# A change to a kernel

A Trainium2 kernel in Tile. Each change is traced through the code before it is run; then its result is given, and at the end why.

## The inputs

From the reference program:

~~~python
kernel_name = 'mk_gnn_preln_d1_gnn_r8_674e66'
~~~

The reference program's inputs, by name, type and shape:

~~~text
x: float32 [6250, 128]
src: int32 [200000]
dst: int32 [200000]
edge_attr_4: float32 [200000, 4]
L0_gnn_t_emb: float32 [512]
L0_gnn_c1_w1: float32 [260, 128]
L0_gnn_c1_b1: float32 [128]
L0_gnn_c1_g: float32 [128]
L0_gnn_c1_bt: float32 [128]
L0_gnn_c1_w2: float32 [128, 128]
L0_gnn_c1_b2: float32 [128]
L0_gnn_c2_w1: float32 [260, 128]
L0_gnn_c2_b1: float32 [128]
L0_gnn_c2_g: float32 [128]
L0_gnn_c2_bt: float32 [128]
L0_gnn_c2_w2: float32 [128, 128]
L0_gnn_c2_b2: float32 [128]
L0_gnn_tm_w: float32 [512, 128]
L0_gnn_tm_b: float32 [128]
L0_gnn_n1_g: float32 [128]
L0_gnn_n1_b: float32 [128]
L0_gnn_n2_g: float32 [128]
L0_gnn_n2_b: float32 [128]
L0_gnn_qw: float32 [128, 128]
L0_gnn_qb: float32 [128]
L0_gnn_kw: float32 [128, 128]
L0_gnn_kb: float32 [128]
L0_gnn_vw: float32 [128, 128]
L0_gnn_vb: float32 [128]
L0_gnn_ew: float32 [4, 8]
L0_gnn_eb: float32 [8]
L0_gnn_ow: float32 [128, 128]
L0_gnn_ob: float32 [128]
L0_gnn_an_g: float32 [128]
L0_gnn_an_b: float32 [128]
~~~

## The kernel

This version passes the check below. Parts that the changes do not touch are left out, as marked.

~~~python
from contextlib import ExitStack
import concourse.bass as bass
import concourse.tile as tile
from concourse import mybir, bass_isa
from concourse.masks import make_identity
from concourse._compat import with_exitstack
FP = mybir.dt.float32
BF = mybir.dt.bfloat16
I32 = mybir.dt.int32
AF = mybir.ActivationFunctionType
ALU = mybir.AluOpType
AX = mybir.AxisListType
DVE = mybir.EngineType.DVE
SP = mybir.EngineType.SP
PSUM = bass.MemoryType.PSUM
DRAM = bass.MemoryType.DRAM
P = 128
D = 128
H = 8
HD = 16
NT = 8
CH = NT * P
# ... lines 23 to 28 stand in the diff
KW = WN + KE
DB = D + H
PITCH = D + 4
VK = H * (HD + 1)
KV = 2 * D
# ... lines 34 to 37 left out
def kernel_body(ctx: ExitStack, tc: tile.TileContext, x, src, dst, eat, w, out):
    nc = tc.nc
    N = x.shape[0]
    EW = src.shape[1]
    NCH = EW // NT
    E = EW * P
    NW = -(-N // P)
    FULL = N // P
    TAIL = N - FULL * P
# ... lines 47 to 52 stand in the diff
    make_identity(nc, ident)
    iota_i = const.tile([P, P], I32, name="iota_i")
    nc.gpsimd.iota(iota_i, pattern=[[1, P]], base=0, channel_multiplier=0)
    iota_pi = const.tile([P, 1], I32, name="iota_pi")
    nc.gpsimd.iota(iota_pi, pattern=[[1, 1]], base=0, channel_multiplier=1)
    iota_j = const.tile([P, P], FP, name="iota_j")
    iota_p = const.tile([P, 1], FP, name="iota_p")
    eps_t = const.tile([P, 1], FP, name="eps_t")
    nc.vector.memset(eps_t, EPS)
    nc.vector.tensor_copy(iota_j, iota_i)
    nc.vector.tensor_copy(iota_p, iota_pi)
# ... lines 64 to 70 stand in the diff
    def centre(pool, t, n):
        mean = pool.tile([P, 2 * H], FP, name="mean")
        np_ = t.shape[0]
        nc.vector.tensor_reduce(mean[:np_, :n], t.rearrange("p (g c) -> p g c", c=HD), AX.X, ALU.add)
        nc.vector.scalar_tensor_tensor(
            t.rearrange("p (g c) -> p g c", c=HD), mean[:np_, :n, None].to_broadcast([np_, n, HD]),
            -1.0 / HD, t.rearrange("p (g c) -> p g c", c=HD), ALU.mult, ALU.add)
    rows = {}
    def load_row(queue, name):
        v = w[name]
        rows[name] = const.tile([P, D], FP, name=f"r_{name}")
        queue.dma_start(
            out=rows[name], in_=bass.AP(tensor=v.tensor, offset=v.offset, ap=[[0, P], [1, D]]))
    def attribute_rows(pool, i):
        t = pool.tile([5, D], FP, name="wcb")
        nc.sync.dma_start(out=t[0:4, :], in_=w[f"c{i}_w1"][2 * D:2 * D + 4, :])
        nc.sync.dma_start(out=t[4:5, :], in_=w[f"c{i}_b1"][None, :])
# ... lines 88 to 103 stand in the diff
    wc_d = {i: dram.tile([KE, D], FP, name=f"wc_d{i}") for i in (1, 2)}
    web_d = dram.tile([KE, DB], FP, name="web_d")
    dwl_d = dram.tile([P, EW], FP, name="dwl_d")
    dmod_d = dram.tile([P, EW], FP, name="dmod_d")
    rel_d = dram.tile([EW, P], FP, name="rel_d")
    nbs_d = dram.tile([EW, P], BF, name="nbs_d")
    nbe_d = dram.tile([EW, P], BF, name="nbe_d")
    dm0 = const.tile([P, EW], BF, name="dm0")
    ef = const.tile([P, EW], BF, name="ef")
    mask = const.tile([P, 2, NCH], FP, name="mask")
    nm2 = const.tile([P, 2, NCH], FP, name="nm2")
    lo_i = const.tile([P, NCH], I32, name="lo_i")
    w0_i = const.tile([P, NCH], I32, name="w0_i")
# ... lines 117 to 166 stand in the diff
        for i in range(-(-m // P)):
            n = min(P, m - i * P)
            nc.tensor.transpose(ps[:n, i, :], t[:, k + i * P:k + i * P + n], ident)
        if full:
            nc.scalar.activation(sb[:, :full, :], ps[:, :full, :], AF.Copy, scale=scale)
            queue.dma_start(
                out=d_[k:k + full * P, :].rearrange("(i q) p -> q i p", q=P), in_=sb[:, :full, :])
# ... lines 174 to 183 stand in the diff
            tc.tile_pool(name="ps_o", bufs=4, space=PSUM) as pso:
        A = h0
        if TAIL:
            nc.vector.memset(A[:, FULL, :], 0.0)
        d_i = pp.tile([P, EW], I32, name="d_i")
        prev_i = pp.tile([P, EW], I32, name="prev_i")
        step = 8
# ... lines 191 to 233 left out
            tp = pst.tile([P, 4, P], FP, name="tp")
# ... lines 235 to 249 left out
        tmp = pp.tile([P, EW], FP, name="tmp")
# ... lines 251 to 259 left out
        for a, (m, tT) in keep.items():
# ... lines 261 to 280 left out
            to_rows(rel, rel_d, 1.0, pst.tile([P, 4, P], FP, name="tp"), rp.tile([P, 4, P], FP, name="sb"), k, nc.scalar)
# ... lines 282 to 294 left out
        nc.vector.tensor_scalar(dm0, tmp, 1.0, None, ALU.subtract)
    NPK = 3
    pk = [const.tile([P, DB], FP, name=f"pk{j}") for j in range(NPK)]
    for t in pk:
        nc.vector.memset(t, 0.0)
# ... lines 300 to 309 stand in the diff
        hi_i = dp.tile([1, NCH], I32, name="hi_i")
        def bank():
            return ps.tile([P, 4, P], FP, name="nd", tag="nd")
        def as_row(t, to):
            for k in range(0, NCH, P):
                n = min(P, NCH - k)
                tp = bank()
# ... lines 317 to 319 left out
                tp = bank()
# ... lines 321 to 335 left out
            nc.vector.tensor_scalar(rows["qb"], rows["qb"], HD ** -0.5, None, ALU.mult)
# ... lines 337 to 343 left out
        def time():
# ... lines 345 to 352 left out
            tp = bank()
            for k in range(KT):
                teb = dp.tile([P, P], FP, name="teb")
                nc.vector.tensor_copy(teb, te[:, k:k + 1].to_broadcast([P, P]))
                nc.tensor.matmul(tp[:, 0, :], lhsT=teb, rhs=tmw[:, k, :], start=(k == 0), stop=(k == KT - 1))
            nc.vector.tensor_tensor(temb, tp[:, 0, :], rows["tm_b"], ALU.add)
# ... lines 359 to 364 stand in the diff
        nc.vector.memset(i2[0:1, 0:1], 0)
        nc.sync.dma_start(out=i2[1:113, :], in_=dst[0:112, :])
        nc.sync.dma_start(out=i2[113:P, :], in_=dst[112:P - 1, :])
        nc.sync.dma_start(out=i2[0:1, 1:], in_=dst[P - 1:P, :EW - 1])
# ... lines 369 to 401 left out
        as_row(red, row[:, 1, :])
        yield
        nc.vector.tensor_copy(hi_i, row[:, 1, :])
        nc.vector.tensor_scalar(hi_i, hi_i, 7, None, ALU.arith_shift_right)
        nc.vector.tensor_copy(row[:, 2, :], hi_i)
# ... lines 407 to 416 stand in the diff
        nc.vector.tensor_copy(f1, i2)
        yield
        nc.vector.scalar_tensor_tensor(f1, f1, 1.0, f2, ALU.add, ALU.mult)
        yield
        nc.vector.tensor_scalar(f1, f1, 1.0, None, ALU.subtract)
# ... lines 422 to 427 left out
    WHY = "a window of the table, by the prep above"
    def value(t, c, engine, top):
        return nc.values_load(t[0:1, c:c + 1] if isinstance(c, int) else t[0:1, bass.ds(c, 1)],
                              engines=[engine], min_val=0, max_val=top,
                              skip_runtime_bounds_check_because=WHY)
# ... lines 433 to 436 left out
        t = pools["ohT"].tile([P, LG, CH], FP, name="ohT")
# ... lines 438 to 451 left out
        k.ohT = pools[c // LG][:, c % LG, :]
        k.pk = pk[c % NPK]
        first = value(lo_i, c, SP, N - 1)
# ... lines 455 to 461 left out
    def gather(k, g, table_d, pause=True):
# ... lines 463 to 466 left out
        with ExitStack() as es:
            if rested and pause:
                es.enter_context(tc.issue_after(rested.pop().ins))
            for t in range(NT):
                last = start(t)
        if pause:
            with tc.issue_after(last.ins):
                for _ in range(REST):
                    last = nc.gpsimd.memset(nst2, 0.0)
                rested.append(last)
    def onehot(k, pools, iota):
        k.oh = pools["oh"].tile([P, NT, P], FP, name="oh")
# ... lines 479 to 484 stand in the diff
                              skip_runtime_bounds_check_because=why)
        lp = pools["left"]
        with tc.For_i(0, nout, 1) as c:
            n = nc.values_load(trips_i[0:1, bass.ds(c, 1)], min_val=0, max_val=NW,
                               skip_runtime_bounds_check_because=why)
            nc.vector.tensor_copy(kf, w0_f[:, bass.ds(c, 1)])
            with tc.For_i(0, n, 1) as r:
                k = Chunk()
                k.src = lp.tile([P, NT], I32, name="l_src")
                nc.sync.dma_start(out=k.src, in_=src[:, bass.ds(c * NT, NT)])
                dw = lp.tile([P, NT], FP, name="l_dw")
                nc.sync.dma_start(out=dw, in_=dwl_d[:, bass.ds(c * NT, NT)])
                k.dm = lp.tile([P, NT], FP, name="l_dm")
                nc.sync.dma_start(out=k.dm, in_=dmod_d[:, bass.ds(c * NT, NT)])
                nc.vector.tensor_scalar(k.dm, k.dm, 1.0, None, ALU.add)
                nc.vector.scalar_tensor_tensor(k.dm, dw, kf, k.dm, ALU.is_equal, ALU.mult)
                nc.vector.tensor_scalar(k.dm, k.dm, 1.0, None, ALU.subtract)
                nc.vector.tensor_scalar(kf, kf, 1.0, None, ALU.add)
                at = nc.values_load(w0_i[0:1, bass.ds(c, 1)], engines=[DVE, SP], min_val=0,
                                    max_val=NW - 1, skip_runtime_bounds_check_because=WHY)
                k.win = nc.s_assert_within(at + r, 0, NW - 1, skip_runtime_bounds_check_because=WHY)
                k.ea = lp.tile([KE, CH], FP, name="l_ea")
                nc.sync.dma_start(out=k.ea, in_=eat[:, bass.ds(c * CH, CH)])
                body(k)
    def left_rows(k, pools, rows_d, tag, shape, bufs):
        lp = pools["left"]
        k.rows = lp.tile([P, DB], FP, name="l_rows")
# ... lines 512 to 514 left out
        k.ohf = lp.tile([P, NT, P], FP, name="l_ohf")
        per = shape[1]
        for a in range(0, NT, per):
            n = min(per, NT - a)
            tp = pools["ps"].tile(shape, FP, name="l_tp", tag=tag, bufs=bufs)
# ... lines 520 to 538 stand in the diff
                ks[n + 1] = ahead(n + 1)
            if n > 4:
                next(aside, None)
            if n in ends:
                run = [ks.pop(c) for c in ends[n]]
                between(run)
                waiting += run
            steps = min([m for m in ends if m > n], default=n + 1) - n
# ... lines 547 to 557 stand in the diff
            nc.sync.dma_start(out=t[WN:KW, :D], in_=wc_d[i])
# ... lines 559 to 569 stand in the diff
            cps = ps_.tile([P, 4 * D], FP, name="cps")
            iota, gam, bet = (cps[:, j * D:(j + 1) * D] for j in range(3))
# ... lines 572 to 582 stand in the diff
                k.m = ps_.tile([P, NT, D], FP, name="m", tag="m", bufs=2)
                for t in range(NT):
                    for j, (lhs, rhs) in enumerate(terms):
                        nc.tensor.matmul(k.m[:, t, :], lhsT=lhs[:, t * P:(t + 1) * P], rhs=rhs,
                                         start=(j == 0), stop=(j == len(terms) - 1))
            def ahead(c):
# ... lines 589 to 594 left out
            def first(k, var, j, held=None):
                k.mt = k.h[:, :, :D]
                with behind(held):
                    nc.vector.tensor_tensor(k.mt, k.m, k.g, ALU.add)
                sq = wk.tile([P, NT, D], FP, name="sq")
# ... lines 600 to 609 stand in the diff
                    k.mt.rearrange("p t (g c) -> p t g c", c=HD), k.mt.rearrange("p t (g c) -> p t g c", c=HD),
                    k.rs.rearrange("p (t g) -> p t g", g=H)[:, :, :, None].to_broadcast([P, NT, H, HD]), ALU.mult)
                nc.vector.tensor_tensor(k.mt, k.mt, over_edges(gam), ALU.mult)
                nc.vector.tensor_tensor(k.mt, k.mt, over_edges(bet), ALU.add)
                return nc.scalar.activation(k.mt, k.mt, AF.Silu)
            def summed(k):
                k.u = ps_.tile([P, PITCH], FP, name="u", tag="u", bufs=2)
# ... lines 617 to 635 stand in the diff
            def by_window(k):
                k.uw = up.tile([P, 2, PITCH], FP, name="uw")
                for q in range(2):
                    nc.scalar.activation(k.uw[:, q, :wide], k.u[:, :wide], AF.Copy,
                                         scale=mask[:, q, k.c:k.c + 1])
# ... lines 641 to 644 left out
            def second(k):
                silu = normed(k)
                oh = onehot(k, pools, iota)
                summed(k)
                if len(state["late"]) > 1:
                    with tc.issue_after(oh.ins):
                        add_late(state["late"].pop(0))
                if state["sums"]:
                    with tc.issue_after(silu.ins):
# ... lines 654 to 664 stand in the diff
            nc.sync.dma_start(out=wcl, in_=wc_d[i])
            def left(k):
                left_rows(k, pools, a_d[i], "m", [P, NT, D], 2)
                k.g = gp.tile([P, NT, D], FP, name="g")
# ... lines 669 to 717 stand in the diff
    for t in pk:
        nc.sync.dma_start(out=t[WN:KW, :], in_=web_d)
# ... lines 720 to 729 stand in the diff
                qe = ps_.tile([P, TB, DB], FP, name="qe", tag="qe", bufs=3)
                for t in range(min(TB, NT - a)):
                    e = slice((a + t) * P, (a + t + 1) * P)
                    for j, (lhs, rhs) in enumerate(terms):
# ... lines 734 to 736 left out
        def logits(k, lg, held=None):
# ... lines 738 to 747 left out
            nc.vector.tensor_tensor(lg, l3, ebs, ALU.add)
        def ahead(c):
            k = loads(c, pools, a_d[3])
            k.g = gp.tile([P, NT, KV], FP, name="g")
            gather(k, k.g, kv_d)
# ... lines 753 to 759 stand in the diff
            logits(k, state["lg"][:, :, state["j"], :], held)
            state["j"] += 1
        def maxima(run, bp):
            n, c0 = len(run), run[0].c
            nb = {}
            for name, d_ in (("nbs", nbs_d), ("nbe", nbe_d)):
                nb[name] = bp.tile([G * H, CH], BF, name=name)
                for j in range(n):
                    c = c0 + j
                    nc.sync.dma_start(
                        out=nb[name][j * H:(j + 1) * H, :],
                        in_=d_[c * NT:(c + 1) * NT, :].rearrange("t p -> (t p)")[None, :].to_broadcast([H, CH]))
            lg, q = state["lg"], n * H
            fw = bp.tile([G * H, CH], FP, name="fw")
            half = CH // 2
            for a in range(2):
                lt = ps_.tile([G * H, 4, P], FP, name="lt", tag="blk")
                for t in range(4):
                    nc.tensor.transpose(lt[:q, t, :], lg[:, 4 * a + t, :n, :].rearrange("p c h -> p (c h)"), ident)
                at = slice(a * half, (a + 1) * half)
                nc.vector.tensor_tensor_scan(
                    fw[:q, at], nb["nbs"][:q, at], lt[:q].rearrange("p t e -> p (t e)"),
                    fw[:q, half - 1:half] if a else -BIG, ALU.add, ALU.max)
            nc.vector.tensor_tensor_scan(
                fw[:q, ::-1], nb["nbe"][:q, ::-1], fw[:q, ::-1], -BIG, ALU.add, ALU.max)
            rm = ps_.tile([P, NT, G, H], FP, name="rm", tag="blk")
            for t in range(NT):
                nc.tensor.transpose(rm[:, t, :n, :].rearrange("p c h -> p (c h)"), fw[:q, t * P:(t + 1) * P], ident[:q, :q])
            wl = wk.tile([P, NT, G, H], FP, name="wl")
            e3 = ef[:, c0 * NT:(c0 + n) * NT].rearrange("p (c t) -> p t c", t=NT)
            for t in range(NT):
                nc.vector.tensor_tensor(
                    wl[:, t, :n, :], rm[:, t, :n, :], e3[:, t, :, None].to_broadcast([P, n, H]), ALU.mult)
            nc.vector.tensor_tensor(lg[:, :, :n, :], lg[:, :, :n, :], rm[:, :, :n, :], ALU.subtract)
            pe = ps_.tile([P, NT, G, H], FP, name="pe", tag="pe")
            nc.scalar.activation(pe[:, :, :n, :], lg[:, :, :n, :], AF.Exp)
            for j, k in enumerate(run):
                k.pe, k.wl = pe[:, :, j, :], wl[:, :, j, :]
            state["j"] = 0
# ... lines 799 to 830 left out
        t3 = flat.rearrange("p (w c) -> p w c", c=VK)
# ... lines 832 to 843 left out
        def second(k):
# ... lines 845 to 856 left out
            state["sums"].append(k)
            return v
        def flush():
            if state["late"]:
                add_late(state["late"].pop())
# ... lines 862 to 869 stand in the diff
        def left(k):
            lp = pools["left"]
            left_rows(k, pools, a_d[3], "qe", [P, TB, DB], 3)
            k.g = gp.tile([P, NT, KV], FP, name="g")
            gather(k, k.g, kv_d, pause=False)
            k.qe = []
            products(k, [(k.ohf.rearrange("p t e -> p (t e)"), k.rows), (k.ea, webl)])
            lg = lp.tile([P, NT, H], FP, name="l_lg")
# ... lines 878 to 895 left out
            nc.vector.tensor_scalar(lg, lg, 0.0, None, ALU.min)
            k.pe = lp.tile([P, NT, H], FP, name="l_pe")
            nc.scalar.activation(k.pe, lg, AF.Exp)
            weighted(k)
            sums(k, VK)
# ... lines 901 to 937 stand in the diff
def kernel(**inputs):
    import numpy as np
    import concourse.bacc as bacc
    from concourse.bass_utils import run_bass_kernel_spmd
    x, src, dst, ea = (np.ascontiguousarray(inputs[n]) for n in ("x", "src", "dst", "edge_attr_4"))
    n_edges = src.shape[0]
    chunks = -(-n_edges // CH)
    def columns(a, fill):
        flat = np.full((chunks * CH,), fill, a.dtype)
# ... lines 947 to 963 left out
~~~

## The check

Each version is built for the chip and then run in the instruction-level simulator with its race detector on. The run must end, and the outputs must be finite and agree with the reference within bounds. A version can fail by a data race, a semaphore race, a deadlock, NaN or inf, wrong values, a read of memory that it has not written, or a refusal by the build. The simulator fills memory that was never written with NaN and refuses most reads of bytes that still belong to an earlier tile. Tile gives a tile its slot at its first write; tiles of one tag take their slots in the order in which the code first writes them, while other ready work may be reordered; a deadlock over slots is found when the kernel is built.

## Change 1, to the kernel above

~~~diff
--- before.py
+++ after.py
@@ -23,6 +23,7 @@
 REST = 4
 G = 8
 GC = 2
+BN = 4
 LG = 2
 WN = 112
 KE = 5
@@ -47,6 +48,10 @@
     const = ctx.enter_context(tc.tile_pool(name="const", bufs=1))
     tab = ctx.enter_context(tc.tile_pool(name="tab", bufs=1))
     dram = ctx.enter_context(tc.tile_pool(name="dram", bufs=1, space=DRAM))
+    gpc = ctx.enter_context(ExitStack())
+    gp_conv = gpc.enter_context(tc.tile_pool(name="gpc", bufs=4))
+    hpc = gpc.enter_context(tc.tile_pool(name="hpc", bufs=1))
+    h0 = hpc.tile([P, NW, D], FP, name="h0")
     def by_chunk(t):
         return t.rearrange("p (c t) -> p c t", t=NT)
     ident = const.tile([P, P], FP, name="ident")
@@ -64,7 +69,7 @@
     minus_p = const.tile([P, 1], FP, name="minus_p")
     nc.vector.tensor_scalar(minus_p, iota_p, -1.0, None, ALU.mult)
     src_i = const.tile([P, EW], I32, name="src_i")
-    wab = {i: const.tile([P, 2 * D], FP, name=f"wab_{i}") for i in (1, 2)}
+    wab = {i: hpc.tile([P, 2 * D], FP, name=f"wab_{i}") for i in (1, 2)}
     def load_wab(i):
         for j in range(2):
             nc.sync.dma_start(out=wab[i][:, j * D:(j + 1) * D], in_=w[f"c{i}_w1"][j * D:(j + 1) * D, :])
@@ -88,16 +93,13 @@
         centre(pool, t, H)
         nc.sync.dma_start(out=wc_d[i], in_=t)
     flat = tab.tile([P, (NW + 1) * VK], FP, name="flat")
-    S = flat[:, :(NW + 1) * D].rearrange("p (w c) -> p w c", c=D)
     U = flat[:, :(NW + 1) * PITCH].rearrange("p (w c) -> p w c", c=PITCH)
     T = flat.rearrange("p (w h c) -> p w h c", h=H, c=HD + 1)
-    icnt = tab.tile([P, NW], FP, name="icnt")
-    some_e = tab.tile([P, NW], FP, name="some_e")
+    cnt = tab.tile([P, 2, NW], FP, name="cnt")
     M = tab.tile([P, NW + 1, H], FP, name="M")
-    nst = tab.tile([P, NW * H], FP, name="nst")
     nst2 = tab.tile([P, NW * H], FP, name="nst2")
     kf = tab.tile([P, 1], FP, name="kf")
-    h2_d = dram.tile([P, NW * D], FP, name="h2_d")
+    h2_d = dram.tile([NW * P, D], FP, name="h2_d")
     a_d = {i: dram.tile([(NW + 1) * P, D], FP, name=f"a_d{i}") for i in (1, 2, 3)}
     b_d = {i: dram.tile([NW * P, D], FP, name=f"b_d{i}") for i in (1, 2)}
     kv_d = dram.tile([NW * P, KV], FP, name="kv_d")
@@ -117,50 +119,12 @@
     w0_f = const.tile([P, NCH], FP, name="w0_f")
     trips_i = const.tile([1, NCH], I32, name="trips_i")
     nout_i = const.tile([1, 1], I32, name="nout_i")
-    def norm(t, tmp, g, scale_bias):
-        c = D // g
-        tv = t[:, :NW, :].rearrange("p w (g c) -> p (w g) c", c=c)
-        qv = tmp[:, :NW, :].rearrange("p w (g c) -> p (w g) c", c=c)
-        n = NW * g
-        nc.vector.tensor_reduce(nst[:, :n], tv, AX.X, ALU.add)
-        nc.vector.scalar_tensor_tensor(
-            tv, nst[:, :n, None].to_broadcast([P, n, c]), -1.0 / c, tv, ALU.mult, ALU.add)
-        nc.scalar.activation(qv, tv, AF.Square)
-        nc.vector.tensor_reduce(nst[:, :n], qv, AX.X, ALU.add)
-        nc.scalar.activation(nst2[:, :n], nst[:, :n], AF.Sqrt, bias=eps_t, scale=1.0 / c)
-        nc.vector.reciprocal(nst[:, :n], nst2[:, :n])
-        nc.vector.tensor_tensor(tv, tv, nst[:, :n, None].to_broadcast([P, n, c]), ALU.mult)
-        t3 = t[:, :NW, :]
-        for r, op in zip(scale_bias, (ALU.mult, ALU.add)):
-            nc.vector.tensor_tensor(t3, t3, r[:, None, :].to_broadcast([P, NW, D]), op)
-    def project(t, rhs, take):
-        n = rhs.shape[-1]
-        per = 512 // n
-        with tc.tile_pool(name="pj", bufs=3) as pj, \
-                tc.tile_pool(name="pj_t", bufs=2, space=PSUM) as pjt, \
-                tc.tile_pool(name="pj_o", bufs=4, space=PSUM) as pjo:
-            for a in range(0, NW, 4):
-                m = min(4, NW - a)
-                tp = pjt.tile([P, 4, P], FP, name="tp")
-                for i in range(m):
-                    nc.tensor.transpose(tp[:, i, :], t[:, a + i, :D], ident)
-                tT = pj.tile([P, 4, P], FP, name="tT")
-                nc.scalar.copy(tT[:, :m, :], tp[:, :m, :])
-                for b in range(0, m, per):
-                    q = min(per, m - b)
-                    o = pjo.tile([P, per, n], FP, name="o")
-                    for i in range(q):
-                        nc.tensor.matmul(o[:, i, :], lhsT=tT[:, b + i, :], rhs=rhs, start=True, stop=True)
-                    take(pj, a + b, q, o)
+    NWD = max(0, (NW - 8) // BN * BN)
+    plans = {}
+    at_i = {i: const.tile([1, NCH], I32, name=f"at_i{i}") for i in (1, 3)}
+    fix_i = {i: const.tile([1, 2], I32, name=f"fix_i{i}") for i in (1, 3)}
     def by_node(table_d, wi, m):
         return table_d[wi * P:(wi + m) * P, :].rearrange("(w p) c -> p w c", p=P)
-    def make_ab(t, i):
-        def take(pj, wi, m, o):
-            ab = pj.tile([P, 2, 2 * D], FP, name="ab")
-            nc.scalar.copy(ab[:, :m, :], o[:, :m, :])
-            nc.sync.dma_start(out=by_node(a_d[i], wi, m), in_=ab[:, :m, :D])
-            nc.scalar.dma_start(out=by_node(b_d[i], wi, m), in_=ab[:, :m, D:])
-        project(t, wab[i], take)
     def to_rows(t, d_, scale, ps, sb, k, queue):
         m = min(4 * P, EW - k)
         full = m // P
@@ -174,10 +138,6 @@
         if n < P:
             nc.scalar.activation(sb[:n, i, :], ps[:n, i, :], AF.Copy, scale=scale)
             queue.dma_start(out=d_[k + i * P:k + m, :], in_=sb[:n, i, :])
-    gpc = ctx.enter_context(ExitStack())
-    gp_conv = gpc.enter_context(tc.tile_pool(name="gpc", bufs=4))
-    hpc = gpc.enter_context(tc.tile_pool(name="hpc", bufs=1))
-    h0 = hpc.tile([P, NW, D], FP, name="h0")
     with tc.tile_pool(name="node0", bufs=1) as np_, tc.tile_pool(name="prep", bufs=1) as pp, \
             tc.tile_pool(name="rot", bufs=3) as rt, tc.tile_pool(name="rows", bufs=2) as rp, \
             tc.tile_pool(name="ps_t", bufs=3, space=PSUM) as pst, \
@@ -300,10 +260,80 @@
     temb = const.tile([P, D], FP, name="temb")
     squares = {n: const.tile([P, D], FP, name=f"w_{n}") for n in ("c1_w2", "c2_w2", "ow")}
     qkv_t = const.tile([P, 3, D], FP, name="qkv_t")
+    def spread(n, g):
+        sizes = [g] * max(0, (n - 5) // g)
+        rest = n - sum(sizes)
+        while rest:
+            s = min(max(rest // 2, 1), g)
+            sizes.append(s)
+            rest -= s
+        return sizes
+    def steps_of(g):
+        ends, n = {}, 0
+        for s in spread(NCH, g):
+            ends[n + s] = list(range(n, n + s))
+            n += s
+        waiting, done, through = 0, 0, []
+        for n in range(NCH + 1):
+            waiting += len(ends.get(n, ()))
+            steps = min([m for m in ends if m > n], default=n + 1) - n
+            k = -(-waiting // steps)
+            waiting, done = waiting - k, done + k
+            through.append(done)
+        return ends, through
+    def plan_batches(i):
+        ends, through = steps_of(G if i == 3 else GC)
+        out = []
+        for n in range(8, NCH - 3, 8):
+            n += 4 if i == 3 else 0
+            if NWD and n + 5 < NCH and (i == 3 or (n in ends and len(ends.get(n + 4, ())) == GC)):
+                out.append((n, max(through[n] - 3, 0)))
+        return out
+    for i in (1, 3):
+        plans[i] = plan_batches(i)
     def deferred(dp, ps):
         def tiles(*names):
             return [dp.tile([P, EW], t, name=n) for n, t in names]
         i1, i2, f1, f2 = tiles(("i1", I32), ("i2", I32), ("f1", FP), ("f2", BF))
+        def batches():
+            later = dp.tile([1, NCH + 1], FP, name="later")
+            zero = dp.tile([1, NCH], FP, name="zero")
+            nc.vector.memset(zero, 0.0)
+            nc.vector.memset(later[:, NCH:], float(NWD))
+            nc.vector.tensor_tensor_scan(
+                later[:, NCH - 1::-1], zero, w0_f[0:1, ::-1], float(NWD), ALU.add, ALU.min)
+            yield
+            nc.vector.memset(zero, float(BN))
+            for i, p in plans.items():
+                if not p:
+                    nc.vector.memset(last[i], 0.0)
+                    continue
+                row = dp.tile([1, NCH], FP, name="brow")
+                for j, (_, k) in enumerate(p):
+                    nc.vector.tensor_copy(row[:, j:j + 1], later[:, k:k + 1])
+                yield
+                n = len(p)
+                row2 = dp.tile([1, NCH], FP, name="brow2")
+                nc.vector.tensor_tensor_scan(row2[:, :n], zero[:, :n], row[:, :n], 0.0, ALU.add, ALU.min)
+                nc.vector.tensor_copy(last[i], row2[:, n - 1:n])
+                nc.vector.tensor_scalar(row[:, :n], row2[:, :n], float(BN), 0.0, ALU.subtract, ALU.max)
+                nc.vector.tensor_copy(at_i[i][:, :n], row[:, :n])
+                yield
+        def to_mend():
+            for i in plans:
+                t = dp.tile([1, 2], FP, name="mend")
+                q = dp.tile([1, 1], I32, name="mend_i")
+                nc.vector.tensor_scalar(t[:, 0:1], last[i], -1.0, float(NWD + BN - 1), ALU.mult, ALU.add)
+                nc.vector.tensor_copy(q, t[:, 0:1])
+                nc.vector.tensor_scalar(q, q, BN.bit_length() - 1, None, ALU.arith_shift_right)
+                nc.vector.tensor_copy(t[:, 0:1], q)
+                nc.vector.tensor_scalar(t[:, 1:2], most, float(NWD // BN) / NCH, None, ALU.mult)
+                nc.vector.tensor_tensor(t[:, 1:2], t[:, 0:1], t[:, 1:2], ALU.max)
+                nc.vector.tensor_tensor(t[:, 0:1], t[:, 1:2], most, ALU.max)
+                nc.vector.tensor_scalar(t[:, 0:1], t[:, 0:1], 1.0, None, ALU.min)
+                nc.vector.tensor_copy(fix_i[i], t)
+        last = {i: dp.tile([1, 1], FP, name=f"last{i}") for i in plans}
+        most = dp.tile([1, 1], FP, name="most")
         red = dp.tile([P, NCH], FP, name="redd")
         is_end = dp.tile([P, 2], FP, name="is_end")
         row = dp.tile([1, 4, NCH], FP, name="row")
@@ -359,6 +389,7 @@
         weights()
         nc.vector.tensor_scalar(nm2, mask, 1.5, 2 * BIG, ALU.subtract, ALU.mult)
         yield
+        yield from batches()
         yield from time()
         yield
         nc.sync.dma_start(out=i1, in_=dst)
@@ -407,10 +438,11 @@
         nc.vector.tensor_tensor(row[:, 2, :], row[:, 2, :], w0_f[0:1, :], ALU.subtract)
         nc.vector.scalar_tensor_tensor(row[:, 2, :], row[:, 2, :], 1.0, row[:, 0, :], ALU.add, ALU.mult)
         nc.vector.tensor_copy(trips_i, row[:, 2, :])
-        most = dp.tile([1, 1], FP, name="most")
         nc.vector.tensor_reduce(most, row[:, 2, :], AX.X, ALU.max)
         nc.vector.tensor_scalar(most, most, 0.5, float(NCH), ALU.is_gt, ALU.mult)
         nc.vector.tensor_copy(nout_i, most)
+        yield
+        to_mend()
         yield
         nc.vector.tensor_scalar(i2, i1, 7, None, ALU.arith_shift_right)
         yield
@@ -479,6 +511,16 @@
         return nc.vector.tensor_tensor(
             k.oh, iota[:, None, :].to_broadcast([P, NT, P]),
             k.dm[:, :, None].to_broadcast([P, NT, P]), ALU.is_equal)
+    def mend(i, body, pools, batch):
+        why = "a count of loops, by the prep above"
+        some = nc.values_load(fix_i[i][0:1, 0:1], min_val=0, max_val=1, skip_runtime_bounds_check_because=why)
+        with tc.For_i(0, some, 1):
+            leftovers(body, pools)
+            if NWD:
+                n = nc.values_load(fix_i[i][0:1, 1:2], min_val=0, max_val=NWD // BN,
+                                   skip_runtime_bounds_check_because=why)
+                with tc.For_i(0, n, 1) as r:
+                    batch(nc.s_assert_within(NWD - BN - r * BN, 0, NWD - BN, skip_runtime_bounds_check_because=WHY))
     def leftovers(body, pools):
         why = "a count of loops, by the prep above"
         nout = nc.values_load(nout_i[0:1, 0:1], min_val=0, max_val=NCH,
@@ -520,19 +562,8 @@
             for t in range(n):
                 nc.tensor.transpose(tp[:, t, :P], k.oh[:, a + t, :], ident)
             nc.scalar.copy(k.ohf[:, a:a + n, :], tp[:, :n, :P])
-    def spread(n, g):
-        sizes = [g] * max(0, (n - 5) // g)
-        rest = n - sum(sizes)
-        while rest:
-            s = min(max(rest // 2, 1), g)
-            sizes.append(s)
-            rest -= s
-        return sizes
-    def pipeline(ahead, first, between, second, flush, g, aside=iter(())):
-        ends, n = {}, 0
-        for s in spread(NCH, g):
-            ends[n + s] = list(range(n, n + s))
-            n += s
+    def pipeline(ahead, first, between, second, flush, g, aside, beside):
+        ends, _ = steps_of(g)
         ks, waiting = {0: ahead(0)}, []
         for n in range(NCH + 1):
             if n + 1 < NCH:
@@ -547,11 +578,172 @@
             held = None
             for _ in range(-(-len(waiting) // steps)):
                 held = second(waiting.pop(0))
+            beside(n)
             if n < NCH:
                 first(ks[n], held)
         for _ in aside:
             pass
         flush()
+    class Nodes:
+        def __init__(self, pool, bank):
+            self.pool, self.bank = pool, bank
+        def tile(self, m, tag, **kw):
+            return self.pool.tile([P, BN, D], FP, name=f"n_{tag}", tag=tag, **kw)[:, :m, :]
+        def turned(self, t, m):
+            tp = self.bank()
+            for j in range(m):
+                nc.tensor.transpose(tp[:, j, :], t[:, j, :], ident)
+            out = self.tile(m, "x")
+            nc.scalar.copy(out, tp[:, :m, :])
+            return out
+        def times(self, tT, m, rhs):
+            o = self.bank()
+            for j in range(m):
+                nc.tensor.matmul(o[:, j, :], lhsT=tT[:, j, :], rhs=rhs, start=True, stop=True)
+            return o[:, :m, :]
+        def deviates(self, A, m):
+            g = A.rearrange("p w (g c) -> p (w g) c", c=HD)
+            n = m * H
+            mean = self.pool.tile([P, BN * H], FP, name="n_mean")[:, :n]
+            nc.vector.tensor_reduce(mean, g, AX.X, ALU.add)
+            nc.vector.scalar_tensor_tensor(
+                g, mean[:, :, None].to_broadcast([P, n, HD]), -1.0 / HD, g, ALU.mult, ALU.add)
+            sq = self.tile(m, "x")
+            nc.scalar.activation(sq, A, AF.Square)
+            self.sq = sq.rearrange("p w (g c) -> p (w g) c", c=HD)
+        def scaled(self, A, m, g, b):
+            n = m * H
+            v = A.rearrange("p w (g c) -> p (w g) c", c=HD)
+            nc.vector.tensor_tensor(v, v, self.rs[:, :n, None].to_broadcast([P, n, HD]), ALU.mult)
+            for r, op in ((g, ALU.mult), (b, ALU.add)):
+                nc.vector.tensor_tensor(A, A, rows[r][:, None, :].to_broadcast([P, m, D]), op)
+    def rows_of(table_d, w, m):
+        at = bass.ds(w * P, m * P) if not isinstance(w, int) else slice(w * P, (w + m) * P)
+        return table_d[at, :].rearrange("(w p) c -> p w c", p=P)
+    def span(w, m):
+        return bass.ds(w, m) if not isinstance(w, int) else slice(w, w + m)
+    def conv_nodes(b, i, w, m):
+        at = span(w, m)
+        c = b.pool.tile([P, 2, BN], FP, name="n_c")
+        if i == 1:
+            nc.vector.tensor_scalar(c[:, 0, :m], U[:, at, D], 1.0, None, ALU.max)
+            nc.vector.tensor_scalar(c[:, 1, :m], U[:, at, D], 1.0, None, ALU.min)
+            nc.vector.reciprocal(c[:, 0, :m], c[:, 0, :m])
+            nc.vector.tensor_copy(cnt[:, :, at], c[:, :, :m])
+        else:
+            nc.vector.tensor_copy(c[:, :, :m], cnt[:, :, at])
+        st = b.tile(m, "x")
+        nc.vector.tensor_tensor(st, U[:, at, :D], c[:, 0, :m, None].to_broadcast([P, m, D]), ALU.mult)
+        yield
+        tT = b.turned(st, m)
+        yield
+        o = b.times(tT, m, squares[f"c{i}_w2"])
+        A = b.tile(m, "A")
+        for j in range(m):
+            nc.vector.scalar_tensor_tensor(
+                A[:, j, :], rows[f"c{i}_b2"], c[:, 1, j:j + 1], o[:, j, :], ALU.mult, ALU.add)
+        b.deviates(A, m)
+        yield
+        nc.vector.tensor_reduce(b.var, b.sq, AX.X, ALU.add)
+        yield "root"
+        b.scaled(A, m, f"n{i}_g", f"n{i}_b")
+        nc.scalar.activation(A, A, AF.Silu)
+        yield
+        if i == 1:
+            nc.vector.tensor_tensor(A, A, temb[:, None, :].to_broadcast([P, m, D]), ALU.add)
+        else:
+            nc.vector.tensor_tensor(A, A, h0[:, at, :], ALU.add)
+            nc.sync.dma_start(out=rows_of(h2_d, w, m), in_=A)
+        tT = b.turned(A, m)
+        yield
+        if i == 1:
+            for half, d_ in ((1, b_d[2]), (0, a_d[2])):
+                o = b.times(tT, m, wab[2][:, half * D:(half + 1) * D])
+                t = b.tile(m, "x")
+                nc.scalar.copy(t, o)
+                nc.sync.dma_start(out=rows_of(d_, w, m), in_=t)
+                yield
+        else:
+            kv = b.pool.tile([P, BN, KV], FP, name="n_kv")[:, :m, :]
+            for j, r in enumerate(("kb", "vb", "qb")):
+                o = b.times(tT, m, qkv_t[:, (1, 2, 0)[j], :])
+                t = kv[:, :, j * D:(j + 1) * D] if j < 2 else b.tile(m, "x")
+                nc.vector.tensor_tensor(t, o, rows[r][:, None, :].to_broadcast([P, m, D]), ALU.add)
+                if j == 1:
+                    nc.sync.dma_start(out=rows_of(kv_d, w, m), in_=kv)
+                if j == 2:
+                    nc.sync.dma_start(out=rows_of(a_d[3], w, m), in_=t)
+                yield
+    def attention_nodes(b, w, m):
+        at = span(w, m)
+        rec = b.pool.tile([P, BN, H], FP, name="n_rec")[:, :m, :]
+        nc.vector.tensor_scalar(rec, T[:, at, :, HD], 1e-6, None, ALU.max)
+        nc.vector.reciprocal(rec, rec)
+        st = b.tile(m, "x")
+        nc.vector.tensor_tensor(
+            st.rearrange("p w (h c) -> p w h c", c=HD), T[:, at, :, :HD],
+            rec[:, :, :, None].to_broadcast([P, m, H, HD]), ALU.mult)
+        hx = [b.pool.tile([P, BN, D], FP, name=f"n_{n}") for n in ("h2", "xr")]
+        nc.sync.dma_start(out=hx[0][:, :m, :], in_=rows_of(h2_d, w, m))
+        whole = m if not isinstance(w, int) else min(m, FULL - w)
+        if whole > 0:
+            nc.sync.dma_start(out=hx[1][:, :whole, :], in_=rows_of(x, w, whole))
+        if whole < m:
+            nc.sync.dma_start(out=hx[1][:TAIL, whole, :], in_=x[FULL * P:N, :])
+        yield
+        tT = b.turned(st, m)
+        yield
+        o = b.times(tT, m, squares["ow"])
+        A = b.tile(m, "A")
+        nc.vector.tensor_tensor(A, o, rows["ob"][:, None, :].to_broadcast([P, m, D]), ALU.add)
+        b.deviates(A, m)
+        yield
+        nc.vector.tensor_reduce(b.var, b.sq, AX.X, ALU.add)
+        yield "root"
+        b.scaled(A, m, "an_g", "an_b")
+        nc.vector.tensor_tensor(A, A, hx[0][:, :m, :], ALU.add)
+        yield
+        if whole > 0:
+            nc.vector.tensor_tensor(A[:, :whole, :], A[:, :whole, :], hx[1][:, :whole, :], ALU.add)
+            nc.sync.dma_start(out=rows_of(out, w, whole), in_=A[:, :whole, :])
+        if whole < m:
+            nc.vector.tensor_tensor(A[:TAIL, whole, :], A[:TAIL, whole, :], hx[1][:TAIL, whole, :], ALU.add)
+            nc.sync.dma_start(out=out[FULL * P:N, :], in_=A[:TAIL, whole, :])
+    def nodes_of(b, i, w, m):
+        return attention_nodes(b, w, m) if i == 3 else conv_nodes(b, i, w, m)
+    def own_root(b, n):
+        sd = b.pool.tile([P, n], FP, name="n_sd")
+        nc.scalar.activation(sd, b.var, AF.Sqrt, bias=eps_t, scale=1.0 / HD)
+        b.rs = b.pool.tile([P, n], FP, name="n_rs")
+        nc.vector.reciprocal(b.rs, sd)
+    def batch_at_once(b, i, w):
+        b.var = b.pool.tile([P, BN * H], FP, name="n_var")
+        for r in nodes_of(b, i, w, BN):
+            if r == "root":
+                own_root(b, BN * H)
+    def last_nodes(i):
+        with tc.tile_pool(name="lastn", bufs=1) as lp, tc.tile_pool(name="lastp", bufs=6, space=PSUM) as ps:
+            n = NW - NWD
+            var, sd, rs = (lp.tile([P, n * H], FP, name=f"ln_{t}") for t in ("var", "sd", "rs"))
+            going = []
+            for a in range(0, n, 3):
+                m = min(3, n - a)
+                b = Nodes(lp_of(lp, a), lambda: ps.tile([P, BN, D], FP, name="ln_ps"))
+                b.var = var[:, a * H:(a + m) * H]
+                b.rs = rs[:, a * H:(a + m) * H]
+                going.append(nodes_of(b, i, NWD + a, m))
+            while going:
+                still = [(g, r) for g, r in ((g, next(g, StopIteration)) for g in going) if r is not StopIteration]
+                if any(r == "root" for _, r in still):
+                    nc.scalar.activation(sd, var, AF.Sqrt, bias=eps_t, scale=1.0 / HD)
+                    nc.vector.reciprocal(rs, sd)
+                going = [g for g, _ in still]
+    class lp_of:
+        def __init__(self, pool, a):
+            self.pool, self.a = pool, a
+        def tile(self, shape, dtype, name, tag=None):
+            rot = {} if tag != "x" else {"bufs": 2}
+            return self.pool.tile(shape, dtype, name=f"{name}_{self.a}", tag=f"{tag or name}_{self.a}", **rot)
     def conv(i):
         nc.vector.memset(U, 0.0)
         for t in pk:
@@ -559,11 +751,11 @@
         wide = D + 1 if i == 1 else D
         with ExitStack() as es:
             pool = lambda n, b, **kw: es.enter_context(tc.tile_pool(name=f"{n}{i}", bufs=b, **kw))
-            pools = {"ohT": pool("ohT", 2), "oh": pool("oh", 3),
+            pools = {"ohT": pool("ohT", 2), "oh": pool("oh", 2),
                      "ps": pool("ps", 1, space=PSUM)}
             hp, gp, wk, vp, up = pool("hp", 1), gp_conv, pool("wk", 2), pool("vp", 2), pool("up", 4)
             ps_ = pools["ps"]
-            hs = [hp.tile([P, NT, PITCH], FP, name=f"h{j}") for j in range(GC + 4)]
+            hs = [hp.tile([P, NT, PITCH], FP, name=f"h{j}") for j in range(GC + 3)]
             if i == 1:
                 for h in hs:
                     nc.vector.memset(h[:, :, D], 1.0)
@@ -572,11 +764,12 @@
             rs_ps = cps[:, 3 * D:]
             for t, s in ((iota, iota_j), (gam, rows[f"c{i}_g"]), (bet, rows[f"c{i}_bt"])):
                 nc.vector.tensor_copy(t, s)
+            np_, nd = pool("np", 1), pool("nd", 1, space=PSUM)
+            nodes = Nodes(np_of(np_), lambda: nd.tile([P, BN, D], FP, name="nd", tag="nd"))
             side = es.enter_context(ExitStack())
             aside = iter(())
             if i == 1:
-                aside = deferred(side.enter_context(tc.tile_pool(name="dp", bufs=1)),
-                                 side.enter_context(tc.tile_pool(name="nd", bufs=1, space=PSUM)))
+                aside = deferred(side.enter_context(tc.tile_pool(name="dp", bufs=1)), nd)
             def over_edges(r):
                 return r[:, None, :].to_broadcast([P, NT, D])
             def hidden(k, terms):
@@ -600,10 +793,14 @@
                 nc.scalar.activation(sq, k.mt, AF.Square)
                 return lambda: nc.vector.tensor_reduce(
                     var[:, j * NT * H:(j + 1) * NT * H], sq.rearrange("p t (g c) -> p (t g) c", c=HD), AX.X, ALU.add)
-            def deviations(n, var):
-                sd = vp.tile([P, GC * NT * H], FP, name="sd")
-                nc.scalar.activation(sd[:, :n], var[:, :n], AF.Sqrt, bias=eps_t, scale=1.0 / HD)
+            NV = GC * NT * H
+            def deviations(n, var, also=0):
+                sd = vp.tile([P, NV + BN * H], FP, name="sd")
+                nc.scalar.activation(sd[:, :n + also], var[:, :n + also], AF.Sqrt, bias=eps_t, scale=1.0 / HD)
                 nc.vector.reciprocal(rs_ps[:, :n], sd[:, :n])
+                if also:
+                    nodes.rs = np_.tile([P, BN * H], FP, name="n_rs")
+                    nc.vector.reciprocal(nodes.rs, sd[:, NV:])
                 return rs_ps
             def normed(k):
                 nc.vector.tensor_tensor(
@@ -617,19 +814,20 @@
                 for t in range(NT):
                     nc.tensor.matmul(k.u[:, :wide], lhsT=k.oh[:, t, :], rhs=k.h[:, t, :wide],
                                      start=(t == 0), stop=(t == NT - 1))
-            state = {"sums": [], "late": [], "var": None, "j": 0, "reduce": []}
+            state = {"sums": [], "late": [], "var": None, "j": 0, "reduce": [], "batch": iter(()), "root": False}
             def first_step(k, held):
                 for f in state["reduce"]:
                     f()
                 if state["j"] == 0:
-                    state["var"] = vp.tile([P, GC * NT * H], FP, name="var")
+                    state["var"] = vp.tile([P, NV + BN * H], FP, name="var")
                 state["reduce"] = [first(k, state["var"], state["j"], held)]
                 state["j"] += 1
             def between(run):
                 for f in state["reduce"]:
                     f()
                 state["reduce"] = []
-                rs = deviations(len(run) * NT * H, state["var"])
+                rs = deviations(len(run) * NT * H, state["var"], BN * H if state["root"] else 0)
+                state["root"] = False
                 for j, k in enumerate(run):
                     k.rs = rs[:, j * NT * H:(j + 1) * NT * H]
                 state["j"] = 0
@@ -654,11 +852,24 @@
                         by_window(state["sums"].pop())
                 state["sums"].append(k)
                 return oh
+            starts = {n: j for j, (n, _) in enumerate(plans[1])}
+            def beside(n):
+                if n in starts:
+                    w = nc.values_load(at_i[1][0:1, starts[n]:starts[n] + 1], engines=[DVE, SP], min_val=0,
+                                       max_val=max(NWD - BN, 0), skip_runtime_bounds_check_because=WHY)
+                    for _ in state["batch"]:
+                        pass
+                    state["batch"] = conv_nodes(nodes, i, w, BN)
+                elif state["var"] is not None:
+                    nodes.var = state["var"][:, NV:]
+                state["root"] |= next(state["batch"], None) == "root"
             def flush():
                 by_window(state["sums"].pop())
                 for k in state["late"]:
                     add_late(k)
-            pipeline(ahead, first_step, between, second, flush, GC, aside)
+                for _ in state["batch"]:
+                    pass
+            pipeline(ahead, first_step, between, second, flush, GC, aside, beside)
             side.close()
             pools["left"] = pool("left", 1)
             wcl = pools["left"].tile([KE, D], FP, name="wcl")
@@ -669,49 +880,23 @@
                 gather(k, k.g, b_d[i], pause=False)
                 k.h = hs[0]
                 hidden(k, [(k.ohf.rearrange("p t e -> p (t e)"), k.rows[:, :D]), (k.ea, wcl)])
-                var = vp.tile([P, GC * NT * H], FP, name="var")
+                var = vp.tile([P, NV + BN * H], FP, name="var")
                 first(k, var, 0)()
                 k.rs = deviations(NT * H, var)[:, :NT * H]
                 normed(k)
                 summed(k)
                 s = U[:, bass.ds(k.win, 1), :wide].rearrange("p o c -> p (o c)")
                 nc.vector.tensor_tensor(s, s, k.u[:, :wide], ALU.add)
-            leftovers(left, pools)
-    def after_conv(i, A):
-        st = U[:, :NW, :D]
-        if i == 1:
-            nc.vector.tensor_scalar(icnt, U[:, :NW, D], 1.0, None, ALU.max)
-            nc.vector.reciprocal(icnt, icnt)
-            nc.vector.tensor_scalar(some_e, U[:, :NW, D], 1.0, None, ALU.min)
-        nc.vector.tensor_tensor(st, st, icnt[:, :, None].to_broadcast([P, NW, D]), ALU.mult)
-        def take(pj, wi, m, o):
-            for j in range(m):
-                nc.vector.scalar_tensor_tensor(
-                    A[:, wi + j, :], rows[f"c{i}_b2"], some_e[:, wi + j:wi + j + 1], o[:, j, :], ALU.mult, ALU.add)
-        project(U, squares[f"c{i}_w2"], take)
-        norm(A, S, H, (rows[f"n{i}_g"], rows[f"n{i}_b"]))
-        nc.scalar.activation(A[:, :NW, :], A[:, :NW, :], AF.Silu)
+            mend(1, left, pools, lambda w: batch_at_once(nodes, i, w))
+        last_nodes(i)
+    class np_of:
+        def __init__(self, pool):
+            self.pool = pool
+        def tile(self, shape, dtype, name, tag=None):
+            rot = {} if tag != "x" else {"bufs": 2}
+            return self.pool.tile(shape, dtype, name=name, tag=tag or name, **rot)
     conv(1)
-    with tc.tile_pool(name="node1", bufs=1) as np_:
-        A = np_.tile([P, NW + 1, D], FP, name="A")
-        after_conv(1, A)
-        nc.vector.tensor_tensor(A[:, :NW, :], A[:, :NW, :], temb[:, None, :].to_broadcast([P, NW, D]), ALU.add)
-        make_ab(A, 2)
     conv(2)
-    with tc.tile_pool(name="node2", bufs=1) as np_:
-        A = np_.tile([P, NW + 1, D], FP, name="A")
-        after_conv(2, A)
-        nc.vector.tensor_tensor(A[:, :NW, :], A[:, :NW, :], h0, ALU.add)
-        nc.sync.dma_start(out=h2_d, in_=A[:, :NW, :].rearrange("p w c -> p (w c)"))
-        def take_qkv(pj, wi, m, o):
-            q = pj.tile([P, D], FP, name="q")
-            nc.vector.tensor_tensor(q, o[:, 0, :D], rows["qb"], ALU.add)
-            nc.sync.dma_start(out=a_d[3][wi * P:(wi + 1) * P, :], in_=q)
-            kv = pj.tile([P, KV], FP, name="kv")
-            nc.vector.tensor_tensor(kv[:, :D], o[:, 0, D:2 * D], rows["kb"], ALU.add)
-            nc.vector.tensor_tensor(kv[:, D:], o[:, 0, 2 * D:], rows["vb"], ALU.add)
-            nc.scalar.dma_start(out=kv_d[wi * P:(wi + 1) * P, :], in_=kv)
-        project(A, qkv_t.rearrange("p k c -> p (k c)"), take_qkv)
     gpc.close()
     nc.vector.memset(flat, 0.0)
     nc.vector.memset(M, -BIG)
@@ -720,10 +905,11 @@
     with ExitStack() as es:
         pool = lambda n, b, **kw: es.enter_context(tc.tile_pool(name=f"{n}a", bufs=b, **kw))
         pools = {"oh": pool("oh", 2), "ps": pool("ps", 1, space=PSUM)}
-        gp, wk, vp = pool("gp", G + 3), pool("wk", 2), pool("vp", 2)
+        gp, wk, vp = pool("gp", G + 2), pool("wk", 2), pool("vp", 2)
         ps_ = pools["ps"]
         iota = ps_.tile([P, D], FP, name="iota")
         nc.vector.tensor_copy(iota, iota_j)
+        nodes = Nodes(np_of(pool("np", 1)), lambda: ps_.tile([P, BN, D], FP, name="nd", tag="blk"))
         TB = 3
         def products(k, terms):
             for a in range(0, NT, TB):
@@ -753,7 +939,7 @@
             k.qe = []
             products(k, [(k.ohT[:KW], k.pk[:KW])])
             return k
-        state = {"sums": [], "late": [], "lg": None, "j": 0}
+        state = {"sums": [], "late": [], "lg": None, "j": 0, "batch": iter(())}
         def first(k, held):
             if state["j"] == 0:
                 state["lg"] = wk.tile([P, NT, G, H], FP, name="lg")
@@ -862,8 +1048,21 @@
             k = state["sums"].pop()
             merge_late(k)
             add_late(k)
+            for _ in state["batch"]:
+                pass
+        starts = {n: j for j, (n, _) in enumerate(plans[3])}
+        def beside(n):
+            if n in starts:
+                w = nc.values_load(at_i[3][0:1, starts[n]:starts[n] + 1], engines=[DVE, SP], min_val=0,
+                                   max_val=max(NWD - BN, 0), skip_runtime_bounds_check_because=WHY)
+                for _ in state["batch"]:
+                    pass
+                nodes.var = nodes.pool.tile([P, BN * H], FP, name="n_var")
+                state["batch"] = attention_nodes(nodes, w, BN)
+            if next(state["batch"], None) == "root":
+                own_root(nodes, BN * H)
         with tc.tile_pool(name="bpa", bufs=1) as bp, tc.tile_pool(name="ohTa", bufs=2) as pools["ohT"]:
-            pipeline(ahead, first, lambda run: maxima(run, bp), second, flush, G)
+            pipeline(ahead, first, lambda run: maxima(run, bp), second, flush, G, iter(()), beside)
         pools["left"] = pool("left", 1)
         webl = pools["left"].tile([KE, DB], FP, name="webl")
         nc.sync.dma_start(out=webl, in_=web_d)
@@ -901,37 +1100,8 @@
             tt = t3[:, bass.ds(k.win, 1), :]
             merge(k, M[:, bass.ds(k.win, 1), :], None, cm[:, None, :], 1)
             add(k, tt, 1)
-        leftovers(left, pools)
-    with tc.tile_pool(name="node3", bufs=1) as np_:
-        A = np_.tile([P, NW + 1, D], FP, name="A")
-        n3 = nst.rearrange("p (w h) -> p w h", h=H)
-        nc.vector.tensor_scalar(n3, T[:, :NW, :, HD], 1e-6, None, ALU.max)
-        nc.vector.reciprocal(nst2, nst)
-        r3 = nst2.rearrange("p (w h) -> p w h", h=H)
-        nc.vector.tensor_tensor(
-            A[:, :NW, :].rearrange("p w (h c) -> p w h c", c=HD), T[:, :NW, :, :HD],
-            r3[:, :, :, None].to_broadcast([P, NW, H, HD]), ALU.mult)
-        def take_o(pj, wi, m, o):
-            nc.vector.tensor_tensor(
-                A[:, wi:wi + m, :], o[:, :m, :], rows["ob"][:, None, :].to_broadcast([P, m, D]), ALU.add)
-        project(A, squares["ow"], take_o)
-        norm(A, S, H, (rows["an_g"], rows["an_b"]))
-        with tc.tile_pool(name="fin", bufs=2) as fp:
-            nc.sync.dma_start(out=S[:, :NW, :].rearrange("p w c -> p (w c)"), in_=h2_d)
-            nc.vector.tensor_tensor(A[:, :NW, :], A[:, :NW, :], S[:, :NW, :], ALU.add)
-            step = 8
-            for a in range(0, NW, step):
-                b = min(a + step, FULL)
-                xt = fp.tile([P, step, D], FP, name="xt")
-                if b > a:
-                    nc.sync.dma_start(out=xt[:, :b - a, :], in_=x[a * P:b * P, :].rearrange("(w p) c -> p w c", p=P))
-                    nc.vector.tensor_tensor(xt[:, :b - a, :], xt[:, :b - a, :], A[:, a:b, :], ALU.add)
-                    nc.scalar.dma_start(out=out[a * P:b * P, :].rearrange("(w p) c -> p w c", p=P), in_=xt[:, :b - a, :])
-                if TAIL and a <= FULL < a + step:
-                    i = FULL - a
-                    nc.sync.dma_start(out=xt[:TAIL, i, :], in_=x[FULL * P:N, :])
-                    nc.vector.tensor_tensor(xt[:TAIL, i, :], xt[:TAIL, i, :], A[:TAIL, FULL, :], ALU.add)
-                    nc.scalar.dma_start(out=out[FULL * P:N, :], in_=xt[:TAIL, i, :])
+        mend(3, left, pools, lambda w: batch_at_once(nodes, 3, w))
+    last_nodes(3)
 _WEIGHTS = ['t_emb', 'c1_w1', 'c1_b1', 'c1_g', 'c1_bt', 'c1_w2', 'c1_b2', 'c2_w1', 'c2_b1', 'c2_g',
             'c2_bt', 'c2_w2', 'c2_b2', 'tm_w', 'tm_b', 'n1_g', 'n1_b', 'n2_g', 'n2_b', 'qw', 'qb',
             'kw', 'kb', 'vw', 'vb', 'ew', 'eb', 'ow', 'ob', 'an_g', 'an_b']
~~~

### Trace

1. Hunks in order.
- Constant `BN = 4`. Pools `gpc` and `hpc` and tile `h0` are created earlier, and `wab` moves from `const` to `hpc`.
- `S`, `icnt`, `some_e` and `nst` go, `cnt` arrives, and `h2_d` becomes [NW*P, D].
- `norm`, `project` and `make_ab` go. `NWD`, `plans`, `at_i` and `fix_i` arrive.
- `spread` moves up. `steps_of`, `plan_batches`, `batches` and `to_mend` are new, and `most` is allocated earlier.
- `mend` wraps `leftovers`, and `pipeline` gets `beside`.
- `Nodes`, `conv_nodes`, `attention_nodes` and `last_nodes` replace the whole-table node phases.
- In conv, `oh` goes 3 to 2, `hs` 6 to 5, `nd` exists for both convs, and `var`/`sd` widen by 32 columns.
- In attention, `gp` goes from G+3 to G+2, and the node bank joins tag `blk`.

2. Is `at_i[1]` written before `beside(8)` loads it? `aside` first steps at n=5 (`if n > 4`): weights and `nm2`. At n=6 come `later`, `zero` and the reverse scan. At n=7 `row` is filled for i=1. At n=8 `row2`, `last[1]` and `at_i[1]` are written, and `next(aside)` stands before `beside(n)` in the loop. The write precedes the read by position, with no trip to spare. `at_i[3]` follows at n=10, far before attention.

3. Is `temb` written before a conv 1 batch adds it? The batch from n=8 yields after `st` (8), `turned` (9), `deviates` (10), "root" (11) and Silu (12), so the add is at n=13. `time()` begins at n=11 and the deferred work is resumed at 12 and 13, each before `beside`. Up to two yields ahead of the `temb` line are safe. Its first lines are left out, so this stays a small open risk. The bodies of `weights()` and of the caller of `load_wab(2)` are also left out. `weights()` runs at n=5, and `wab[2]` is needed at n=14.

4. Does the batch see finished windows? After D calls of conv's `second`, one chunk sits in `sums` and two in `late`. Running it: second(3) is the first to call `add_late`, for chunk 0. So D-3 chunks are added, and the plan uses `through[n] - 3`. `through` counts the same ceil(waiting/steps) as `pipeline`, and `beside` follows `second`. `later[k]` is the suffix minimum of `w0_f` capped by NWD, so windows below it get no further main-loop addition. Attention's `flush` shows one `late` and one `sums` entry, a shallower delay, so minus 3 is on the safe side.

5. Coverage. `row2` is min(previous + 4, row) and row never falls, so a batch spans [row2-4, row2), or [0,4) when row2 < 4. Early spans can contain unfinished windows, over a zeroed U or T, hence finite. The next span starts no later than the previous `row2`, so they are recomputed. What is left up to NWD is ceil((NWD-last)/4) batches, taken from the top by `NWD - BN - r * BN`. With leftovers `most` = NCH and the count becomes NWD/BN: everything is redone after the `leftovers` loop. Windows NWD..NW-1 belong to `last_nodes`. The gap closes.

6. The shared square root. For start n=8 the root step is at n=11. Chunk 10 allocated `state["var"]` in `first_step` at n=10, and `beside(11)` sets `nodes.var` to its columns NV: onward. Chunk 11 shares that tile. `between` at n=12 reads [:128+32], as the plan demands `len(ends.get(n + 4, ())) == GC`. All 160 columns are written by then: chunk 10's reduce, chunk 11's in `between`, and the node reduce. `nodes.rs` is written there and read in `beside(12)`. The last start has n+5 < NCH, so no root is pending at flush. Outside the plan `also` is 0.

7. Tag `x`, two slots, conv 1: st (0), tT (1), sq (0), second tT (1), half 1's t (0), half 0's t (whichever slot is free). The last may reuse tT's slot, yet `o = b.times(...)` has already read tT, and the copy into t depends on that very matmul; no cycle. Conv 2's third output lands in slot 0. In attention: st, tT, sq, fine.

8. PSUM in conv: cps 1 bank, `m` 8*128*4 = 4 KiB twice = 4, `u` 2, `nd` 1: 8 of 8. Conv 1 had the same total with its old `nd`. The deferred work and nodes share the one `nd` bank; every node tile is written and consumed within one step, so nothing of theirs is held across a yield. Attention adds no tag, and [P,4,128] is exactly one bank. `last_nodes` uses 6 banks after the others close.

9. Reduced buffers. `hs` of 5: chunk c's sum is traced two trips after `first(c)`, before `first(c+5)`. The selecting index is left out. `oh` of 2: each is consumed by `summed` in the same `second`. `gp` of 10: at n=8 chunks 0..9 are live, exactly ten; ahead(10) at n=9 needs chunk 0's slot, and second(0) was traced at n=8. At n=16, chunks 8..17 make ten again. No deadlock over slots follows.

10. Engines of the dynamic index. `w` is loaded on DVE and SP. Its users are vector reads of U, T, `h0` and `cnt`, and `nc.sync` DMAs. ScalarE and TensorE see only pool tiles. When a new `w` loads, the old generator may still drain (conv 2's q at n+8) with its own earlier value. `c[:, 1, j:j+1]` is a [P,1] fp32 pointer, and the `scalar_tensor_tensor` has only `o` in PSUM, within the one-PSUM-input limit of the Trainium skill's PSUM page. Four start=True matmuls in a bank accumulate nothing, so clearing bits over the bank does no harm.

11. Overlapping writes to `out` from two batches: could these be unordered? The Trainium skill's DMA page says that one queue does not order DMAs. Tag `A` has one slot, so the next batch's first write to A waits for the earlier output DMA's completion, and its own DMA comes after. `mend` rewrites through the same tag. `last_nodes(3)` touches disjoint rows. `a_d`, `kv_d` and `h2_d` are DRAM tiles with tracked accesses, and conv 1 only writes the index-2 tables.

12. The tail: `whole = min(m, FULL - w)`, and a TAIL window goes by `[:TAIL, whole]`; dynamic spans end at NWD ≤ NW-8, inside FULL. `cnt` is written for all windows in conv 1 before conv 2 reads it. In `last_nodes` the groups step together, so `var` is complete when the one Sqrt reads it. `fix_i` follows `most` in the deferred order. `lp_of` and `np_of` exist before `conv(1)` is called.

13. SBUF: conv gains roughly 10 KiB of node tiles and gives back one `h` and one `oh`, 8 KiB together, plus `nst`. Attention gains about 10 KiB and gives back 8 KiB of `gp` and 2 KiB of `wab`. The totals are not formed here.

14. Weighing: no fault is found in printed lines. The riskiest new access is the load of `at_i[1]` at n=8, closed by `next(aside, None)` standing before `beside(n)`; then `temb` at n=13, resting on omitted yields. The forecast is a pass, with residual risk in the left-out lines and in space.

Verdict before the run: it passes the check (chance of passing: 77 in 100).

### Result

The version passed the check. It also gave the right result on a Trainium2 chip.

## Why change 1 passed

A near version produced NaN or inf:

~~~text
NonfiniteError: a_d3_98 has 14336 nan elements, 100%
~~~

From that version to this one:

~~~diff
--- before.py
+++ after.py
@@ -858,4 +858,6 @@
                     w = nc.values_load(at_i[1][0:1, starts[n]:starts[n] + 1], engines=[DVE, SP], min_val=0,
                                        max_val=max(NWD - BN, 0), skip_runtime_bounds_check_because=WHY)
+                    for _ in state["batch"]:
+                        pass
                     state["batch"] = conv_nodes(nodes, i, w, BN)
                 elif state["var"] is not None:
@@ -866,4 +868,6 @@
                 for k in state["late"]:
                     add_late(k)
+                for _ in state["batch"]:
+                    pass
             pipeline(ahead, first_step, between, second, flush, GC, aside, beside)
             side.close()
@@ -1045,4 +1049,6 @@
             merge_late(k)
             add_late(k)
+            for _ in state["batch"]:
+                pass
         starts = {n: j for j, (n, _) in enumerate(plans[3])}
         def beside(n):
@@ -1050,4 +1056,6 @@
                 w = nc.values_load(at_i[3][0:1, starts[n]:starts[n] + 1], engines=[DVE, SP], min_val=0,
                                    max_val=max(NWD - BN, 0), skip_runtime_bounds_check_because=WHY)
+                for _ in state["batch"]:
+                    pass
                 nodes.var = nodes.pool.tile([P, BN * H], FP, name="n_var")
                 state["batch"] = attention_nodes(nodes, w, BN)
~~~

The easiest place to break is the step count of a node batch against the spacing of its starts. `plan_batches` starts batches 8 trips apart, and `beside` advances one by a single `next` per trip. The conv 2 path of `conv_nodes` has nine parts: `st`, `turned`, `deviates`, "root", Silu, second `turned`, then k, v and q. Started at n, it would reach q at n+8, exactly when the next start replaces `state["batch"]`. The q part holds `nc.sync.dma_start(out=rows_of(a_d[3], w, m), in_=t)`.

`for _ in state["batch"]: pass` before the replacement runs that part, and the same loop in `flush` finishes the last batch if it runs out of trips. The near version lacks both, so the part that writes the `a_d[3]` rows never runs for a batch that a later one replaces at n+8, while `kv_d`, written at n+7, is complete unless the last batch runs out of trips. Its message names `a_d3_98` with 14336 NaN elements; 112 * 128 = 14336, likely one `WN`-row window load in attention.

Conv 1 has eight parts, so only its last batch can be cut, at n+7 beyond NCH. Attention has six, ending at n+5 < NCH, so there the added loops find nothing left. The rule comes from the code; the NaN fill is the checker's.

The trace in hindsight. The forecast was right, but the deciding point was only brushed. Step 10 says "the old generator may still drain (conv 2's q at n+8)", which recounts correctly, yet uses it only to discuss the index `w`. No step counts the nine parts against the spacing of 8, or tests that the last batch finishes. Step 14 names the `at_i[1]` load as the riskiest access instead.

One printed detail is wrong without effect: step 10 lists `cnt` only among vector reads at the dynamic index, but conv 1 also writes it there, with `nc.vector.tensor_copy(cnt[:, :, at], c[:, :, :m])`. That is still VectorE, so the step's conclusion stands. The 160 columns, 8 banks, ten `gp` tiles and the D-3 additions all recount.

Steps 3 and 9 rested on left-out lines (`time()`, `weights()`, the `hs` index), and step 13 on an unformed space total. The pass settles these doubts for the check's inputs: `temb`, `wab[2]` and space are in order.

To carry over. When work is split into a generator advanced once per trip and replaced at fixed starts, count its parts on every branch against the spacing and the trips left after the last start. Then find the line that drains the rest before replacement and at the end.
